# A change to a kernel

A Trainium2 kernel in raw Bass. Each change is traced through the code before it is run; then its result is given, and at the end why.

## The inputs

From the reference program:

~~~python
kernel_name = 'mk_cond_seq_d2_seqx_r2_1227d1'
~~~

The reference program's inputs, by name, type and shape:

~~~text
x: float32 [16, 512, 512]
condB_t: float32 [16]
itok_B_0_7: int32 [16]
L0_cond_W1: float32 [128, 512]
L0_cond_b1: float32 [512]
L0_cond_W2: float32 [512, 512]
L0_cond_b2: float32 [512]
L0_cond_Wsc: float32 [512, 512]
L0_cond_bsc: float32 [512]
L0_cond_Wsh: float32 [512, 512]
L0_cond_bsh: float32 [512]
L0_cond_gamma: float32 [512, 512]
L0_cond_beta: float32 [512, 512]
L0_cond_W_in: float32 [512, 512]
L0_cond_b_in: float32 [512]
L0_cond_W_out: float32 [512, 512]
L0_cond_b_out: float32 [512]
L1_cond_Wi: float32 [8, 512, 2048]
L1_cond_bi: float32 [8, 2048]
L1_cond_Wo: float32 [8, 2048, 512]
L1_cond_bo: float32 [8, 512]
L1_cond_gamma: float32 [8, 512]
L1_cond_beta: float32 [8, 512]
~~~

## The kernel

This version passes the check below. Parts that the changes do not touch are left out, as marked.

~~~python
from contextlib import ExitStack
import numpy as np
import concourse.bass as bass
from concourse import mybir
P = 128
F32 = mybir.dt.float32
F32R = mybir.dt.float32r
I32 = mybir.dt.int32
ACT = mybir.ActivationFunctionType
ALU = mybir.AluOpType
AXIS_X = mybir.AxisListType.X
B, S, D = 16, 512, 512
EMB = 128
EXPERTS, HID = 8, 2048
DC = D // P
ST = S // P
HT = HID // P
STEPS = B * HT
FIRST_PAIR = 2
# ... lines 20 to 22 left out
B1, B2, BSC, BSH, BIN, BOUT = (i * DC for i in range(6))
TURN_1 = 6.28125
TURN_2 = round((2 * np.pi - TURN_1) * 2**20) / 2**20
# ... lines 26 to 48 stand in the diff
        yield b - 1
def const_columns():
    half = EMB // 2
    step = np.float32(-np.log(10000.0) / (half - 1))
    freq = np.exp((np.arange(half, dtype=np.float32) * step).astype(np.float64)).astype(np.float32)
# ... lines 54 to 60 stand in the diff
        def sb(name, shape, dt=F32):
            return ctx.enter_context(nc.sbuf_tensor(name, shape, dt))
        def ps(name):
# ... lines 64 to 71 stand in the diff
        work = sb("work", [P, DC, S])
        h_hi = sb("h_hi", [P, DC, S], F32R)
        h_lo = sb("h_lo", [P, DC, S], F32R)
        x2_hi = [sb(f"x2_hi{n}", [P, DC, S], F32R) for n in range(2)]
        x2_lo = [sb(f"x2_lo{n}", [P, DC, S], F32R) for n in range(2)]
        NSTAGE = 3
        stage = sb("stage", [P, NSTAGE, 2, 2, 512])
        NWI, NWO = 2, 3
# ... lines 80 to 83 left out
        g_sb = sb("g_sb", [P, 2, S])
        NG = 3
        g_hi = sb("g_hi", [P, NG, S], F32R)
        g_lo = sb("g_lo", [P, NG, S], F32R)
# ... lines 88 to 90 left out
        bi_sb = sb("bi_sb", [P, 2, HT + DC])
        cc = sb("cc", [P, 3])
        table_use = sb("table_use", [P, 1])
        small_sb = sb("small_sb", [P, 6 * DC])
        idx = sb("idx", [1, B], I32)
# ... lines 96 to 104 stand in the diff
        mv = sb("mv", [P, 2, 2])
        mv_all = sb("mv_all", [P, 2, P, 2])
        mean_bn = sb("mean_bn", [P, 2, 6])
# ... lines 108 to 113 left out
        dev = sb("dev", [P, 2, 2])
        bn_r = sb("bn_r", [P, ST, 6])
        mv_r = sb("mv_r", [P, ST, 2])
# ... lines 117 to 130 stand in the diff
        ld_x = [sem("ld_x0"), sem("ld_x1")]
        ld_stage = [sem(f"ld_stage{n}") for n in range(NSTAGE)]
        ld_bi = [sem("ld_bi0"), sem("ld_bi1")]
        ld_rows = sem("ld_rows")
        st_y = sem("st_y")
        s_enc = sem("s_enc")
        s_sin = sem("s_sin")
# ... lines 138 to 144 stand in the diff
        s_dev, s_mean0, s_sq, s_var0 = sem("s_dev"), sem("s_mean0"), sem("s_sq"), sem("s_var0")
        s_half = sem("s_half")
        s_bn = sem("s_bn")
        s_mv = sem("s_mv")
# ... lines 149 to 158 left out
        s_a = sem("s_a")
# ... lines 160 to 169 left out
        s_r, s_rbn, s_rmv, s_rcen, s_rout = (sem(f"s_r{n}") for n in ("", "bn", "mv", "cen", "out"))
        s_rve, s_rstd = sem("s_rve"), sem("s_rstd")
        ticks = range(STEPS + LAG)
# ... lines 173 to 175 left out
            return mean_var(b, which)[:, 0:1]
        def rstd(b, which):
            return rstd_all[:, 2 * (b % 2) + which:2 * (b % 2) + which + 1]
        def block_bank(b, which, m):
            return blk_ps[m % 2] if b else out_acc[m]
        stat_bank = [out_acc[DC - 1], out_acc[0]]
        block = ctx.enter_context(nc.Block())
        @block.sync
        def _(sp):
            chunked = "(c p) n -> p c n"
# ... lines 186 to 210 stand in the diff
                  .then_inc(ld_x[b % 2], 16)
# ... lines 212 to 218 stand in the diff
                sp.dma_start(stage[:, slot].rearrange("p a b n -> p (a b n)"), src) \
                  .then_inc(ld_stage[slot], 16)
            def load_bi(b, expert):
                if b >= 2:
                    sp.wait_ge(s_ghi, HT * (b - 1))
                    sp.wait_ge(s_bo, DC * (b - 1))
                sp.dma_start(bi_sb[:, b % 2, :], expert_bi[bass.ds(expert, 1)]
                             .rearrange("e p n -> p (e n)")).then_inc(ld_bi[b % 2], 16)
            def load_rows(b, expert):
                if b >= 1:
                    sp.wait_ge(s_rout, ST * b)
                sp.dma_start(rows[:, :, :].rearrange("p a n -> p (a n)"),
                             expert_rows[bass.ds(expert, 1), :].to_broadcast([P, 2 * D])) \
                  .then_inc(ld_rows, 16)
            def store_y(b):
                sp.wait_ge(s_rout, ST * (b + 1))
                sp.dma_start(y[b].rearrange("(s p) n -> p s n", p=P), r_sb[:, :, :]) \
                  .then_inc(st_y, 16)
            expert = sp.value_load(idx[0:1, 0:1], min_val=0, max_val=EXPERTS - 1)
            per = HT // 2
            load_bi(0, expert)
            for b in range(B):
                for j in range(per):
# ... lines 242 to 246 left out
                    if j == 4 and b + 2 < B:
                        load_x(b + 2)
                row_expert = expert
                if b + 1 < B:
                    expert = sp.value_load(idx[0:1, b + 1:b + 2], min_val=0, max_val=EXPERTS - 1)
                    load_bi(b + 1, expert)
            store_y(B - 2)
            load_rows(B - 1, row_expert)
            for s in range(ST):
                sp.wait_ge(s_rout, ST * (B - 1) + s + 1)
                sp.dma_start(y[B - 1, s * P:(s + 1) * P, :], r_sb[:, s, :]).then_inc(st_y, 16)
# ... lines 258 to 266 stand in the diff
            def keep_warm(bank, n):
                for _ in range(n):
                    pe.matmul(bank[:, :], zeros[:, 0:P], zeros, start=True, stop=True)
            def average_of(which, col, src):
                cols = src.shape[1]
# ... lines 272 to 298 stand in the diff
                return last
            def block_products(b, which, m, c):
                cols = slice(m * P, (m + 1) * P)
# ... lines 302 to 310 stand in the diff
                        pe.wait_ge(s_hlo, DC * turn_of(b, which) + c + 1)
                    last = block_products(b, which, m, c)
                    if c == DC - 1:
                        last.then_inc(s_blk, 1)
            def block_tile(b, which, m):
                if m >= 2:
                    pe.wait_ge(s_x2 if which else s_a, DC * b + m - 1)
                elif which:
                    pe.wait_ge(s_a, DC * b + m + 3)
                else:
                    pe.wait_ge(s_x2, DC * (b - 1) + m + 3)
                for c in range(DC):
                    if m == 0:
                        pe.wait_ge(s_hlo, DC * turn_of(b, which) + c + 1)
                    last = block_products(b, which, m, c)
                last.then_inc(s_blk, 1)
            def up(k):
                b, i = divmod(k, HT)
# ... lines 329 to 331 left out
                for c in range(DC):
                    if i == 0:
                        pe.wait_ge(s_x2lo, DC * b + c + 1)
                    last = three(hid_ps[k % 2][:, :], (wi_hi[:, k % NWI, c, :], wi_lo[:, k % NWI, c, :]),
                                 (x2_hi[b % 2][:, c, :], x2_lo[b % 2][:, c, :]),
                                 start=(c == 0), stop=(c == DC - 1))
                last.then_inc(s_up, 1)
            def down(k, tiles=range(ST)):
                b, i = divmod(k, HT)
                pe.wait_ge(s_wolo, k + 1)
                pe.wait_ge(s_glo, k + 1)
                for s in tiles:
                    if i == 0 and b >= 1:
                        pe.wait_ge(s_r, ST * (b - 1) + s + 1)
                    cols = slice(s * P, (s + 1) * P)
                    last = three(out_acc[s][:, :], (g_hi[:, k % NG, cols], g_lo[:, k % NG, cols]),
                                 (wo_hi[:, k % NWO, :], wo_lo[:, k % NWO, :]),
                                 start=(i == 0), stop=(i == HT - 1))
# ... lines 350 to 371 stand in the diff
                if 0 <= k - LAG < STEPS - LAG:
                    down(k - LAG).then_inc(s_down, 1)
            for s in range(ST):
                for k in range(STEPS - LAG, STEPS):
                    last = down(k, [s])
            last.then_inc(s_down, LAG)
        @block.scalar
        def _(act):
            def copy(out, in_):
                return act.activation(out, in_, ACT.Copy)
            def load_table(function):
                act.activation(table_use[:, :], cc[:, 0:1], function)
# ... lines 384 to 394 stand in the diff
            def wi_hi_part(k):
                slot = k // 2 % NSTAGE
                act.wait_ge(ld_stage[slot], 16 * (k // 2 // NSTAGE + 1))
                if k >= NWI:
                    act.wait_ge(s_up, k - NWI + 1)
                copy(wi_hi[:, k % NWI].rearrange("p c n -> p (c n)"), stage[:, slot, k % 2, 0, :]) \
                    .then_inc(s_wihi, 1)
            def wo_hi_part(k):
# ... lines 403 to 405 left out
                copy(wo_hi[:, k % NWO, :], stage[:, slot, k % 2, 1, :]).then_inc(s_wohi, 1)
            def gelu(k):
                b, i = divmod(k, HT)
# ... lines 409 to 413 left out
                act.activation(g_sb[:, k % 2, :], hid_ps[k % 2][:, :], ACT.Gelu,
                               bias=bi_sb[:, b % 2, i:i + 1]).then_inc(s_gelu, 1)
                if k >= NG:
                    act.wait_ge(s_down, k - NG + 1)
                act.activation(g_hi[:, k % NG, :], hid_ps[k % 2][:, :], ACT.Gelu,
# ... lines 419 to 424 stand in the diff
            def h_hi_part(b, which, c):
                if turn_of(b, which):
                    act.wait_ge(s_blk, DC * turn_of(b, which))
                act.wait_ge(s_silu, DC * turn_of(b, which) + c + 1)
                copy(h_hi[:, c, :], work[:, c, :]).then_inc(s_hhi, 1)
            def a_evac(b, m):
                act.wait_ge(s_blk, DC * turn_of(b, 0) + m + 1)
                act.activation(work[:, m, :], block_bank(b, 0, m)[:, :], ACT.Identity,
                               bias=small_sb[:, BIN + m:BIN + m + 1]).then_inc(s_a, 1)
            def x2_hi_part(b, m):
                if m == 0 and b >= 2:
                    act.wait_ge(s_up, HT * (b - 1))
                act.wait_ge(s_x2, DC * b + m + 1)
                copy(x2_hi[b % 2][:, m, :], x_sb[b % 2][:, m, :]).then_inc(s_x2hi, 1)
            def bo_part(b, m):
                act.wait_ge(s_x2lo, DC * b + m + 1)
                if m == 0:
                    act.wait_ge(ld_bi[b % 2], 16 * (b // 2 + 1))
                xm = x_sb[b % 2][:, m, :]
                act.activation(xm, xm, ACT.Identity, bias=bi_sb[:, b % 2, HT + m:HT + m + 1]) \
                   .then_inc(s_bo, 1)
            def norm_end(b, which, chunks=range(DC)):
# ... lines 447 to 482 stand in the diff
                    for b, _ in block_a_due(k, silu_at):
                        for c in range(DC):
                            silu(b, which, c)
# ... lines 486 to 503 stand in the diff
                dve.bn_stats(bn[:, m, :], src[:, m, :]).then_inc(s_bn, 1)
                if m == DC - 1:
                    dve.wait_ge(s_bn, DC * (turn + 1))
                    dve.bn_aggr(mv[:, which, :], bn[:, :, :]).then_inc(s_mv, 1)
            def totals(b, which):
                turn = turn_of(b, which) - 2
                both = mv_all[:, which, :, :]
                dve.wait_ge(ld_mv, 16 * (turn + 1))
                dve.bn_stats(mean_bn[:, which, :], both[:, :, 0]).then_inc(s_mean_bn, 1)
                dve.tensor_reduce(var_sum[:, which:which + 1], both[:, :, 1], AXIS_X, ALU.add) \
                   .then_inc(s_var_sum, 1)
                dve.wait_ge(s_mean_bn, turn + 1)
                dve.bn_aggr(mean_var(b, which), mean_bn[:, which, :]).then_inc(s_mean, 1)
            def first_mean(which):
                bank = stat_bank[which]
                dve.wait_ge(s_avg, 2 * which + 1)
                dve.tensor_tensor(dev[:, which, 0:1], mv[:, which, 0:1], bank[:, 0:1], ALU.subtract) \
                   .then_inc(s_dev, 1)
                dve.tensor_copy(mean(0, which), bank[:, 0:1]).then_inc(s_mean0, 1)
                dve.wait_ge(s_dev, which + 1)
                dve.scalar_tensor_tensor(out=dev[:, which, 1:2], in0=dev[:, which, 0:1],
                                         scalar=dev[:, which, 0:1], in1=mv[:, which, 1:2],
                                         op0=ALU.mult, op1=ALU.add).then_inc(s_sq, 1)
            def first_var(which):
                dve.wait_ge(s_avg, 2 * which + 2)
                dve.tensor_scalar(mean_var(0, which)[:, 1:2], stat_bank[which][:, 1:2], EPS_A, None,
                                  ALU.add).then_inc(s_var0, 1)
            def centre(b, which, c):
                if b == 0:
                    dve.wait_ge(s_mean0, which + 1)
# ... lines 534 to 553 stand in the diff
                lo_part(h_lo[:, c, :], work[:, c, :], h_hi[:, c, :]).then_inc(s_hlo, 1)
            def x2_evac(b, m):
                dve.wait_ge(s_blk, DC * turn_of(b, 1) + m + 1)
                xm = x_sb[b % 2][:, m, :]
                bank = block_bank(b, 1, m)
                dve.scalar_tensor_tensor(out=xm, in0=bank[:, :],
                                         scalar=small_sb[:, BOUT + m:BOUT + m + 1], in1=xm,
                                         op0=ALU.add, op1=ALU.add).then_inc(s_x2, 1)
            def x2_lo_part(b, m):
                dve.wait_ge(s_x2hi, DC * b + m + 1)
                lo_part(x2_lo[b % 2][:, m, :], x_sb[b % 2][:, m, :], x2_hi[b % 2][:, m, :]) \
                    .then_inc(s_x2lo, 1)
            def turn(b, q):
# ... lines 567 to 572 left out
                src = quad(x_sb[b % 2], h).rearrange("p c (t q j) -> p c t q j", q=P // BLOCK, j=BLOCK)
                dst = quad(x2_turned, s).rearrange("p t (c q j) -> p c t q j", q=P // BLOCK, j=BLOCK)
                dve.transpose(dst[:, :, :, h, :], src[:, :, :, s, :]).then_inc(s_turn, 1)
# ... lines 576 to 578 left out
            def wi_lo_part(k):
                dve.wait_ge(s_wihi, k + 1)
                lo_part(wi_lo[:, k % NWI].rearrange("p c n -> p (c n)"),
                        stage[:, k // 2 % NSTAGE, k % 2, 0, :],
                        wi_hi[:, k % NWI].rearrange("p c n -> p (c n)")).then_inc(s_wilo, 1)
            def wo_lo_part(k):
                dve.wait_ge(s_wohi, k + 1)
                lo_part(wo_lo[:, k % NWO, :], stage[:, k // 2 % NSTAGE, k % 2, 1, :],
                        wo_hi[:, k % NWO, :]).then_inc(s_wolo, 1)
            def r_evac(b, s):
# ... lines 589 to 593 left out
                else:
                    dve.wait_ge(s_down, HT * (b + 1))
# ... lines 596 to 603 left out
            def r_centre(b, s):
                dve.wait_ge(ld_rows, 16 * (b + 1))
                dve.wait_ge(s_rmv, ST * b + s + 1)
                dve.scalar_tensor_tensor(out=r_sb[:, s, :], in0=r_sb[:, s, :],
                                         scalar=mv_r[:, s, 0:1], in1=rows[:, 0, :],
                                         op0=ALU.subtract, op1=ALU.mult).then_inc(s_rcen, 1)
            def r_out(b, s):
                dve.wait_ge(s_rstd, ST * b + s + 1 if b == B - 1 else ST * (b + 1))
                dve.wait_ge(s_rcen, ST * b + s + 1)
                dve.scalar_tensor_tensor(out=r_sb[:, s, :], in0=r_sb[:, s, :],
                                         scalar=rstd_r[:, s:s + 1], in1=rows[:, 1, :],
                                         op0=ALU.mult, op1=ALU.add).then_inc(s_rout, 1)
            dve.memset(minus_half[:, :], -0.5).then_inc(s_half, 1)
            dve.memset(average[:, :], 1.0 / P).then_inc(s_average, 1)
            dve.wait_ge(ld_t, 32)
            ang, tmp, turns, red = (enc[:, n, :] for n in range(4))
            dve.tensor_scalar(ang, t_sb[:, :], 5000.0, cc[:, 0:1], ALU.mult, ALU.mult).then_inc(s_enc, 1)
            dve.wait_ge(s_enc, 1)
            dve.tensor_scalar(tmp, ang, float(1 / (2 * np.pi)), cc[:, 1:2], ALU.mult, ALU.add) \
               .then_inc(s_enc, 1)
            dve.wait_ge(s_enc, 2)
            dve.tensor_scalar(turns, tmp, ROUND, ROUND, ALU.add, ALU.subtract).then_inc(s_enc, 1)
            for n, (part, src) in enumerate(((TURN_1, ang), (TURN_2, red), (TURN_3, red))):
                dve.wait_ge(s_enc, 3 + n)
                dve.scalar_tensor_tensor(out=red, in0=turns, scalar=-part, in1=src,
                                         op0=ALU.mult, op1=ALU.add).then_inc(s_enc, 1)
            dve.wait_ge(s_enc, 6)
# ... lines 631 to 699 stand in the diff
                    for m in range(DC):
                        stats(b, 0, m)
                for which, (totals_at, centre_at, affine_at, split_at) in enumerate(
                        ((X_TOTALS, X_CENTRE, X_AFFINE, X_SPLIT), (A_TOTALS, A_CENTRE, A_AFFINE, A_SPLIT))):
                    for b, _ in block_a_due(k, totals_at):
                        totals(b, which)
                    for stage_at, stage_of in ((centre_at, centre), (affine_at, affine),
                                               (split_at, h_lo_part)):
# ... lines 708 to 714 stand in the diff
                        turn(k // HT, q)
                for stage_at, stages in ((R_STATS, (r_stats, r_mean_var)),
# ... lines 717 to 721 left out
            for i in range(ST + 2):
                if i < ST:
                    r_evac(B - 1, i)
                    r_stats(B - 1, i)
                    r_mean_var(B - 1, i)
                if 1 <= i <= ST:
                    r_centre(B - 1, i - 1)
                if i >= 2:
                    r_out(B - 1, i - 2)
        @block.gpsimd
# ... lines 732 to 738 stand in the diff
                pool.dma_start(mv_all[:, which, :, :].rearrange("p a n -> p (a n)"),
                               mv_dram[turn:turn + 1, :].to_broadcast([P, 2 * P])) \
                    .then_inc(ld_mv, 16)
# ... lines 742 to 746 left out
            def norm_rstd(b, which):
                turn = turn_of(b, which) - 2
                pool.wait_ge(s_var_sum, turn + 1)
                pool.tensor_scalar(var_part[:, 0:1], var_sum[:, which:which + 1], 1.0 / P, EPS_A,
                                   ALU.mult, ALU.add).then_inc(s_ve, 1)
                pool.wait_ge(s_mean, turn + 1)
                pool.wait_ge(s_ve, turn + 1)
                pool.tensor_tensor(var_part[:, 1:2], var_part[:, 0:1], mean_var(b, which)[:, 1:2],
                                   ALU.add).then_inc(s_ve2, 1)
                pool.wait_ge(s_ve2, turn + 1)
                power(b, which, var_part[:, 1:2])
            def norm_stats(b, which):
                spread(b, which)
                norm_rstd(b, which)
            def row_stats(b, s, n=1):
                pool.wait_ge(s_rmv, ST * b + s + n)
                pool.tensor_scalar(ve_r[:, s:s + n], mv_r[:, s:s + n, 1], 1.0, EPS_B, ALU.mult, ALU.add) \
                    .then_inc(s_rve, n)
# ... lines 765 to 788 stand in the diff
                row_stats(B - 1, s)
def pack_experts(Wi, Wo):
    wi = Wi.reshape(EXPERTS, DC, P, HT, P).transpose(0, 3, 2, 1, 4).reshape(EXPERTS, HT, P, D)
    wo = Wo.reshape(EXPERTS, HT, P, D)
    both = np.concatenate([wi, wo], axis=3).reshape(EXPERTS, HT // 2, 2, P, 2 * D)
    return np.ascontiguousarray(both.transpose(0, 1, 3, 2, 4).reshape(EXPERTS, HT // 2, P, 4 * D))
def kernel(**inputs):
    import concourse.bacc as bacc
    from concourse.bass_utils import run_bass_kernel_spmd
    a = {name: np.asarray(value) for name, value in inputs.items()}
    A = {name[8:]: value for name, value in a.items() if name.startswith("L0_cond_")}
    E = {name[8:]: value for name, value in a.items() if name.startswith("L1_cond_")}
    def columns(v):
        return v.reshape(-1, P).T
    arrays = {
        "xT": a["x"].transpose(0, 2, 1),
        "t": a["condB_t"],
        "itok": a["itok_B_0_7"],
# ... lines 807 to 814 stand in the diff
                                     E["bo"].reshape(EXPERTS, DC, P).transpose(0, 2, 1)], axis=2),
        "expert_rows": np.concatenate([E["gamma"], E["beta"]], axis=1),
    }
    arrays = {f"in_{name}": np.ascontiguousarray(value) for name, value in arrays.items()}
    nc = bacc.Bacc("TRN2", target_bir_lowering=False, num_devices=1)
    args = {name[3:]: nc.dram_tensor(name, value.shape, mybir.dt.from_np(value.dtype),
                                     kind="ExternalInput").ap() for name, value in arrays.items()}
    args["y"] = nc.dram_tensor("out_y", (B, S, D), F32, kind="ExternalOutput").ap()
    args["mv_dram"] = nc.dram_tensor("mv_dram", (2 * B, 2 * P), F32, kind="Internal").ap()
    build(nc, **args)
    result = run_bass_kernel_spmd(nc, [arrays], core_ids=[0])
    return result.results[0]["out_y"]
~~~

## The check

Each version is built for the chip and then run in the instruction-level simulator with its race detector on. The run must end, and the outputs must be finite and agree with the reference within bounds. A version can fail by a data race, a semaphore race, a deadlock, NaN or inf, wrong values, a read of memory that it has not written, or a refusal by the build. The simulator fills memory that was never written with NaN and refuses most reads of bytes that still belong to an earlier tile.

## Change 1, to the kernel above

~~~diff
--- before.py
+++ after.py
@@ -26,23 +26,27 @@
 TURN_3 = float(2 * np.pi - TURN_1 - TURN_2)
 ROUND = float(3 << 22)
 PI_BELOW = 3.1415925
-X_STATS, X_TOTALS, X_CENTRE, X_AFFINE, X_SILU, X_SPLIT, W_IN_AT = -3, -1, -1, 0, 0, 1, 2
-A_TOTALS, A_CENTRE, A_AFFINE, A_SILU, A_SPLIT, W_OUT_AT = 7, 8, 9, 9, 10, 11
-BO_AT = 15
+X_STATS, X_TOTALS, X_CENTRE, X_AFFINE, X_SILU, X_SPLIT, W_IN = range(7)
+A_TOTALS, A_CENTRE, A_AFFINE, A_SILU, A_SPLIT, W_OUT, BO = range(7, 14)
+STAGE_AT = {X_STATS: (-3,), X_TOTALS: (-1,), X_CENTRE: (-1,), X_AFFINE: (0,), X_SILU: (0,),
+            X_SPLIT: (1,), W_IN: (2, 3, 4, 5),
+            A_TOTALS: (7,), A_CENTRE: (8,), A_AFFINE: (9,), A_SILU: (9,), A_SPLIT: (10,),
+            W_OUT: (11, 12, 13, 14), BO: (15,)}
+STAGE_AT_1 = STAGE_AT | {X_STATS: (), X_TOTALS: (1,), X_CENTRE: (1,), X_AFFINE: (2,),
+                         X_SILU: (3,), X_SPLIT: (4,), W_IN: (5, 5, 6, 6), A_TOTALS: (8,)}
+BO_FIRST = 1
 R_EVAC, R_STATS, R_CENTRE, R_OUT = 2, 6, 11, 12
 TURN_AT = {2: (0, 1), 3: (1, 6), 4: (6, 11), 5: (11, 16)}
 BLOCK = 32
+WIDE = 112
 QUADS = [(h, s) for h in range(P // BLOCK) for s in range(P // BLOCK)]
-STATS_TURN = [0, 2, 1] + list(range(3, 2 * B))
-def stats_turn(b, which):
-    return STATS_TURN[2 * b + which]
 def turn_of(b, which):
     return 2 * b + which
-def block_a_due(k, at, tiles=1):
-    for m in range(tiles):
-        b, rest = divmod(k - at - m, HT)
-        if rest == 0 and 1 <= b + 1 < B:
-            yield b + 1, m
+def block_a_due(k, stage):
+    for b in range(1, B):
+        for m, at in enumerate((STAGE_AT_1 if b == 1 else STAGE_AT)[stage]):
+            if k == HT * (b - 1) + at:
+                yield b, m
 def last_norm_due(k, at):
     b, rest = divmod(k - at, HT)
     if rest == 0 and 0 <= b - 1 < B - 1:
@@ -54,7 +58,7 @@
     turns = np.repeat(np.float32([0.0, 0.25]), half)
     radians = np.repeat(np.float32([0.0, np.pi / 2]), half)
     return np.stack([np.concatenate([freq, freq]), turns, radians], axis=1).astype(np.float32)
-def build(nc, xT, t, itok, consts, small, W1, W2, Wsc, Wsh, gammaT, betaT, W_in, W_out,
+def build(nc, xT, t, itok, consts, small, W1, W2, cond_w, affine, W_in, W_out,
           expert_w, expert_bi, expert_rows, mv_dram, y):
     ctx = ExitStack()
     with ctx:
@@ -64,8 +68,7 @@
             return ctx.enter_context(nc.psum_tensor(name, [P, 512], F32))
         def sem(name):
             return ctx.enter_context(nc.semaphore(name))
-        gamma_sb = sb("gamma_sb", [P, DC, S])
-        beta_sb = sb("beta_sb", [P, DC, S])
+        affine_sb = sb("affine_sb", [P, DC, 2, S])
         w_hi = [sb(f"w{n}_hi", [P, DC, D], F32R) for n in range(2)]
         w_lo = [sb(f"w{n}_lo", [P, DC, D], F32R) for n in range(2)]
         x_sb = [sb(f"x{n}", [P, DC, S]) for n in range(2)]
@@ -96,9 +99,8 @@
         t_sb = sb("t_sb", [P, B])
         enc = sb("enc", [P, 4, B])
         enc_sin = sb("enc_sin", [P, B])
-        m1 = sb("m1", [P, DC, BLOCK])
-        m2 = sb("m2", [P, DC, BLOCK])
-        mlp_turned = [sb(f"mlp_turned{n}", [P, DC, BLOCK]) for n in range(3)]
+        m1 = sb("m1", [P, DC, WIDE])
+        m2 = sb("m2", [P, DC, WIDE])
         scale_sb = sb("scale_sb", [P, DC, B])
         shift_sb = sb("shift_sb", [P, DC, B])
         bn = sb("bn", [P, DC, 6])
@@ -117,14 +119,17 @@
         ve_r = sb("ve_r", [P, ST])
         rstd_r = sb("rstd_r", [P, ST])
         w1_raw = g_sb[:, 0, :]
-        w2_raw, wsc_raw, wsh_raw = (
-            stage[:, n].rearrange("p a b n -> p (a b) n") for n in range(3))
+        w2_raw = stage[:, 0].rearrange("p a b n -> p (a b) n")
+        def cond_raw(m):
+            return stage[:, 1 + m // 2, m % 2].rearrange("p k (c n) -> p k c n", n=P)
         w_raw = [r_sb, x2_turned]
         out_acc = [ps(f"out_acc{n}") for n in range(ST)]
         hid_ps = [ps(f"hid_ps{n}") for n in range(2)]
         blk_ps = [ps(f"blk_ps{n}") for n in range(2)]
-        ld_small, ld_t, ld_w1, ld_w2, ld_wsc, ld_wsh = (
-            sem(f"ld_{n}") for n in ("small", "t", "w1", "w2", "wsc", "wsh"))
+        ld_small, ld_idx, ld_t, ld_w1, ld_w2 = (
+            sem(f"ld_{n}") for n in ("small", "idx", "t", "w1", "w2"))
+        ld_cond = [sem(f"ld_cond{m}") for m in range(DC)]
+        ld_first = [sem(f"ld_first{c}") for c in range(DC)]
         ld_affine = [sem(f"ld_affine{c}") for c in range(DC)]
         ld_w_in = [sem(f"ld_w_in{c}") for c in range(DC)]
         ld_w_out = sem("ld_w_out")
@@ -138,7 +143,6 @@
         s_mm1, s_mm2, s_mmsc, s_mmsh = (sem(f"s_mm{n}") for n in ("1", "2", "sc", "sh"))
         s_m1, s_m2, s_cond = sem("s_m1"), sem("s_m2"), sem("s_cond")
         s_pad = sem("s_pad")
-        s_mturn = sem("s_mturn")
         s_zero, s_average = sem("s_zero"), sem("s_average")
         s_whi, s_wlo = sem("s_whi"), [sem("s_wlo0"), sem("s_wlo1")]
         s_avg = sem("s_avg")
@@ -186,25 +190,31 @@
             sp.dma_start(t_sb[:, :], t.partition_broadcast(P)).then_inc(ld_t, 16)
             sp.dma_start(cc[:, :], consts).then_inc(ld_t, 16)
             sp.dma_start(w1_raw, W1).then_inc(ld_w1, 16)
+            sp.dma_start(small_sb[:, :], small).then_inc(ld_small, 16)
             def load_whole(dst, src, done):
                 sp.dma_start(dst[:, :, :], src.rearrange(chunked, p=P)).then_inc(done, 16)
-            def load_chunk(c, *parts):
-                for dst, src, done in parts:
-                    sp.dma_start(dst[:, c, :], src[c * P:(c + 1) * P, :]).then_inc(done[c], 16)
-            load_whole(x_sb[0], xT[0], ld_x[0])
-            sp.dma_start(small_sb[:, :], small).then_inc(ld_small, 16)
-            sp.dma_start(idx[:, :], itok.rearrange("(a b) -> a b", a=1)).then_inc(ld_small, 16)
+            def load_cond(m):
+                sp.dma_start(cond_raw(m), cond_w[m].rearrange("p (k c n) -> p k c n", k=2, n=P)) \
+                  .then_inc(ld_cond[m], 16)
+            def load_layer(c):
+                sp.dma_start(affine_sb[:, c], affine[c].rearrange("p (a n) -> p a n", a=2)) \
+                  .then_inc(ld_affine[c], 16)
+                sp.dma_start(w_raw[0][:, c, :], W_in[c * P:(c + 1) * P, :]).then_inc(ld_w_in[c], 16)
             load_whole(w2_raw, W2, ld_w2)
-            load_chunk(0, (gamma_sb, gammaT, ld_affine), (beta_sb, betaT, ld_affine))
-            load_whole(wsc_raw, Wsc, ld_wsc)
-            load_whole(wsh_raw, Wsh, ld_wsh)
-            load_chunk(0, (w_raw[0], W_in, ld_w_in))
-            for c in range(1, DC):
-                load_chunk(c, (gamma_sb, gammaT, ld_affine), (beta_sb, betaT, ld_affine),
-                           (w_raw[0], W_in, ld_w_in))
+            for c in range(DC):
+                sp.dma_start(x_sb[0][:, c, :], xT[0, c * P:(c + 1) * P, :]).then_inc(ld_first[c], 16)
+            load_cond(0)
+            load_layer(0)
+            load_cond(1)
+            load_cond(2)
+            load_layer(1)
+            load_cond(3)
+            load_layer(2)
+            load_layer(3)
             load_whole(w_raw[1], W_out, ld_w_out)
+            sp.dma_start(idx[:, :], itok.rearrange("(a b) -> a b", a=1)).then_inc(ld_idx, 16)
             load_whole(x_sb[1], xT[1], ld_x[1])
-            sp.wait_ge(ld_small, 32)
+            sp.wait_ge(ld_idx, 16)
             def load_x(b):
                 sp.wait_ge(s_turn, len(QUADS) * (b - 1))
                 sp.dma_start(x_sb[b % 2][:, :, :], xT[b].rearrange(chunked, p=P)) \
@@ -212,7 +222,10 @@
             def load_pair(p, expert):
                 slot = p % NSTAGE
                 if p < NSTAGE:
-                    sp.wait_ge((s_mm2, s_mmsc, s_mmsh)[p], 1)
+                    if p:
+                        sp.wait_ge(s_mmsh, 2 * p)
+                    else:
+                        sp.wait_ge(s_mm2, DC)
                 else:
                     sp.wait_ge(s_wolo, 2 * (p - NSTAGE) + 2)
                 src = expert_w[bass.ds(expert, 1), p % (HT // 2)].rearrange("e p n -> p (e n)")
@@ -258,9 +271,9 @@
             sp.wait_ge(st_y, 16 * (B - 1 + ST))
         @block.tensor
         def _(pe):
-            def layer(bank, src, w):
+            def group(bank, m, w, src):
                 for c in range(DC):
-                    last = pe.matmul(bank[0:BLOCK, :], src[:, c, :], w[:, c, :],
+                    last = pe.matmul(bank[:, m * WIDE:(m + 1) * WIDE], w[:, c, :], src[:, c, :],
                                      start=(c == 0), stop=(c == DC - 1))
                 return last
             zeros = x2_hi[0][:, 0, :]
@@ -272,27 +285,36 @@
                 pe.matmul(stat_bank[which][:, col:col + cols], average[:, :], src,
                           start=True, stop=True).then_inc(s_avg, 1)
             pe.wait_ge(s_zero, 1)
-            keep_warm(hid_ps[0], 10)
+            keep_warm(hid_ps[0], 12)
             pe.wait_ge(ld_w1, 16)
             pe.wait_ge(s_sin, 1)
             for m in range(DC):
                 last = pe.matmul(blk_ps[0][:, m * B:(m + 1) * B], w1_raw[:, m * P:(m + 1) * P],
                                  enc_sin[:, :], start=True, stop=True)
             last.then_inc(s_mm1, 1)
+            keep_warm(hid_ps[0], 5)
+            pe.wait_ge(s_pad, 1)
+            pe.wait_ge(ld_w2, 16)
+            pe.wait_ge(s_m1, DC)
+            for m in range(DC):
+                group(blk_ps[1], m, w2_raw[:, :, m * P:(m + 1) * P], m1).then_inc(s_mm2, 1)
             pe.wait_ge(s_average, 1)
             pe.wait_ge(s_mv, 1)
             average_of(0, 0, mv[:, 0, 0:1])
-            pe.wait_ge(ld_w2, 16)
-            pe.wait_ge(s_pad, 1)
-            pe.wait_ge(s_m1, DC)
-            layer(blk_ps[1], m1, w2_raw).then_inc(s_mm2, 1)
+            pe.wait_ge(s_pad, 2)
+            pe.wait_ge(s_m2, DC)
+            def scale_of(m):
+                pe.wait_ge(ld_cond[m], 16)
+                group(hid_ps[0], m, cond_raw(m)[:, 0], m2).then_inc(s_mmsc, 1)
+            def shift_of(m):
+                group(hid_ps[1], m, cond_raw(m)[:, 1], m2).then_inc(s_mmsh, 1)
+            scale_of(0)
             pe.wait_ge(s_sq, 1)
             average_of(0, 1, dev[:, 0, 1:2])
-            pe.wait_ge(s_m2, 1)
-            pe.wait_ge(ld_wsc, 16)
-            layer(hid_ps[0], m2, wsc_raw).then_inc(s_mmsc, 1)
-            pe.wait_ge(ld_wsh, 16)
-            layer(hid_ps[1], m2, wsh_raw).then_inc(s_mmsh, 1)
+            shift_of(0)
+            for m in (1, 2):
+                scale_of(m)
+                shift_of(m)
             def three(dst, w, xs, start=False, stop=False):
                 for i, (wp, xp) in enumerate(((0, 0), (0, 1), (1, 0))):
                     last = pe.matmul(dst, w[wp], xs[xp], start=start and i == 0, stop=stop and i == 2)
@@ -302,9 +324,7 @@
                 return three(block_bank(b, which, m)[:, :],
                              (w_hi[which][:, c, cols], w_lo[which][:, c, cols]),
                              (h_hi[:, c, :], h_lo[:, c, :]), start=(c == 0), stop=(c == DC - 1))
-            def first_block(b, which):
-                order = [(m, c) for c in range(DC // 2) for m in range(DC)] + \
-                        [(m, c) for m in range(DC) for c in range(DC // 2, DC)]
+            def first_block(b, which, order):
                 for m, c in order:
                     if m == 0:
                         pe.wait_ge(s_wlo[which], c + 1)
@@ -350,22 +370,23 @@
                     if i == HT - 1 and s < ST - 1:
                         last.then_inc(s_acc, 1)
                 return last
-            keep_warm(out_acc[0], 6)
-            for _ in range(4):
-                pe.matmul(out_acc[0][:, 0:256], zeros[:, 0:P], zeros[:, 0:256], start=True, stop=True)
-            first_block(0, 0)
+            first_block(0, 0, [(m, 0) for m in range(DC)])
+            scale_of(DC - 1)
+            shift_of(DC - 1)
+            first_block(0, 0, [(m, c) for c in range(1, DC) for m in range(DC)])
+            keep_warm(blk_ps[1], 8)
+            pe.wait_ge(s_mv, turn_of(0, 1) + 1)
+            average_of(1, 0, mv[:, 1, 0:1])
             keep_warm(blk_ps[1], 4)
-            pe.wait_ge(s_mv, stats_turn(0, 1) + 1)
-            average_of(1, 0, mv[:, 1, 0:1])
-            keep_warm(blk_ps[1], 3)
             pe.wait_ge(s_sq, 2)
             average_of(1, 1, dev[:, 1, 1:2])
-            keep_warm(blk_ps[1], 10)
-            first_block(0, 1)
+            keep_warm(blk_ps[1], 16)
+            first_block(0, 1, [(m, c) for c in range(DC // 2) for m in range(DC)] +
+                        [(m, c) for m in range(DC) for c in range(DC // 2, DC)])
             for k in ticks:
-                for b, m in block_a_due(k, W_IN_AT, DC):
+                for b, m in block_a_due(k, W_IN):
                     block_tile(b, 0, m)
-                for b, m in block_a_due(k, W_OUT_AT, DC):
+                for b, m in block_a_due(k, W_OUT):
                     block_tile(b, 1, m)
                 if 0 <= k < STEPS:
                     up(k)
@@ -384,11 +405,22 @@
             act.wait_ge(s_enc, 8)
             act.activation(enc_sin[:, :], enc[:, 3, :], ACT.Sin).then_inc(s_sin, 1)
             load_table(ACT.Silu)
-            act.wait_ge(ld_small, 32)
+            act.wait_ge(ld_small, 16)
             act.wait_ge(s_mm1, 1)
             for m in range(DC):
                 act.activation(m1[:, m, 0:B], blk_ps[0][:, m * B:(m + 1) * B], ACT.Silu,
                                bias=small_sb[:, B1 + m:B1 + m + 1]).then_inc(s_m1, 1)
+            def cond_part(out, bank, m, bias_col):
+                return act.activation(out, bank[:, m * WIDE:m * WIDE + B], ACT.Identity,
+                                      bias=small_sb[:, bias_col + m:bias_col + m + 1])
+            for m in range(DC):
+                act.wait_ge(s_mm2, m + 1)
+                cond_part(m2[:, m, 0:B], blk_ps[1], m, B2).then_inc(s_m2, 1)
+            def scale_shift(m):
+                act.wait_ge(s_mmsc, m + 1)
+                cond_part(scale_sb[:, m, :], hid_ps[0], m, BSC).then_inc(s_cond, 1)
+                act.wait_ge(s_mmsh, m + 1)
+                cond_part(shift_sb[:, m, :], hid_ps[1], m, BSH).then_inc(s_cond, 1)
             def w_hi_part(n, c):
                 act.wait_ge(ld_w_out if n else ld_w_in[c], 16)
                 copy(w_hi[n][:, c, :], w_raw[n][:, c, :]).then_inc(s_whi, 1)
@@ -419,6 +451,7 @@
                                bias=bi_sb[:, b % 2, i:i + 1]).then_inc(s_ghi, 1)
             def silu(b, which, c):
                 at = work[:, c, :]
+                act.wait_ge(s_cond, 2 * (c + 1) if turn_of(b, which) == 0 else 2 * DC)
                 act.wait_ge(s_aff, DC * turn_of(b, which) + c + 1)
                 act.activation(at, at, ACT.Silu, scale=scale_sb[:, c, b:b + 1],
                                bias=shift_sb[:, c, b:b + 1]).then_inc(s_silu, 1)
@@ -447,36 +480,38 @@
                 for c in chunks:
                     silu(b, which, c)
                     h_hi_part(b, which, c)
-            for c in range(2):
+            for c in range(DC):
                 w_hi_part(0, c)
-            act.wait_ge(s_cond, 2)
-            for c in range(DC):
+                scale_shift(c)
                 norm_end(0, 0, [c])
-                if c + 2 < DC:
-                    w_hi_part(0, c + 2)
-            for c in range(DC):
+            for c in range(DC // 2):
                 w_hi_part(1, c)
             for m in range(DC):
                 a_evac(0, m)
+            for c in range(DC // 2, DC):
+                w_hi_part(1, c)
             for k in range(FIRST_PAIR):
                 wi_hi_part(k)
                 wo_hi_part(k)
             norm_end(0, 1)
+            load_table(ACT.Gelu)
             for m in range(DC):
                 x2_hi_part(0, m)
-            for m in range(DC):
-                bo_part(0, m)
-            load_table(ACT.Gelu)
             for k in ticks:
+                if k == 1:
+                    wi_hi_part(k + 1)
                 if 0 <= k - 1 < STEPS:
                     gelu(k - 1)
-                if FIRST_PAIR <= k + 1 < STEPS:
+                if FIRST_PAIR < k + 1 < STEPS:
                     wi_hi_part(k + 1)
                 if FIRST_PAIR <= k < STEPS:
                     wo_hi_part(k)
-                for b, m in block_a_due(k, W_OUT_AT, DC):
+                for b, m in block_a_due(k, W_OUT):
                     x2_hi_part(b, m)
-                for b, _ in block_a_due(k, BO_AT):
+                if k == BO_FIRST:
+                    for m in range(DC):
+                        bo_part(0, m)
+                for b, _ in block_a_due(k, BO):
                     for m in range(DC):
                         bo_part(b, m)
                 for which, (silu_at, split_at) in enumerate(((X_SILU, X_SPLIT), (A_SILU, A_SPLIT))):
@@ -486,18 +521,20 @@
                     for b, _ in block_a_due(k, split_at):
                         for c in range(DC):
                             h_hi_part(b, which, c)
-                for b, m in block_a_due(k, W_IN_AT, DC):
+                for b, m in block_a_due(k, W_IN):
                     a_evac(b, m)
         @block.vector
         def _(dve):
             def lo_part(out, full, hi):
                 return dve.tensor_tensor(out, full, hi.bitcast(F32), ALU.subtract)
             def stats(b, which, m):
-                turn = stats_turn(b, which)
-                if which == 0:
-                    dve.wait_ge(ld_x[b % 2], 16 * (b // 2 + 1))
+                turn = turn_of(b, which)
+                if which:
+                    dve.wait_ge(s_a, DC * b + m + 1)
+                elif b == 0:
+                    dve.wait_ge(ld_first[m], 16)
                 else:
-                    dve.wait_ge(s_a, DC * b + m + 1)
+                    dve.wait_ge(ld_x[b % 2], 16 * ((b + 1) // 2))
                 if turn >= 1:
                     dve.wait_ge(s_mv, turn)
                 src = work if which else x_sb[b % 2]
@@ -534,20 +571,20 @@
                 else:
                     dve.wait_ge(s_mean, turn_of(b, which) - 1)
                 if (b, which) == (0, 0):
-                    dve.wait_ge(ld_affine[c], 32)
+                    dve.wait_ge(ld_affine[c], 16)
                 else:
                     dve.wait_ge(s_hlo, DC * turn_of(b, which))
                 src = work if which else x_sb[b % 2]
                 dve.scalar_tensor_tensor(out=work[:, c, :], in0=src[:, c, :],
                                          scalar=mean(b, which),
-                                         in1=gamma_sb[:, c, :], op0=ALU.subtract, op1=ALU.mult) \
+                                         in1=affine_sb[:, c, 0, :], op0=ALU.subtract, op1=ALU.mult) \
                    .then_inc(s_cen, 1)
             def affine(b, which, c):
                 at = work[:, c, :]
                 dve.wait_ge(s_stat, turn_of(b, which) + 1)
                 dve.wait_ge(s_cen, DC * turn_of(b, which) + c + 1)
                 dve.scalar_tensor_tensor(out=at, in0=at, scalar=rstd(b, which),
-                                         in1=beta_sb[:, c, :], op0=ALU.mult, op1=ALU.add) \
+                                         in1=affine_sb[:, c, 1, :], op0=ALU.mult, op1=ALU.add) \
                    .then_inc(s_aff, 1)
             def h_lo_part(b, which, c):
                 dve.wait_ge(s_hhi, DC * turn_of(b, which) + c + 1)
@@ -631,69 +668,63 @@
             dve.tensor_scalar(tmp, red, cc[:, 2:3], PI_BELOW, ALU.add, ALU.min).then_inc(s_enc, 1)
             dve.wait_ge(s_enc, 7)
             dve.tensor_scalar(red, tmp, -PI_BELOW, None, ALU.max).then_inc(s_enc, 1)
-            def layer_out(n, bank, done, out, bias_col):
-                dve.wait_ge(done, 1)
-                cols = out.shape[2]
-                src = bank[0:BLOCK, :].rearrange("p (m q j) -> p m q j", q=P // BLOCK, j=BLOCK)
-                for q in range(P // BLOCK):
-                    dve.transpose(mlp_turned[n][BLOCK * q:BLOCK * (q + 1), :, :], src[:, :, q, :]) \
-                       .then_inc(s_mturn, 1)
-                dve.wait_ge(s_mturn, P // BLOCK * (n + 1))
-                bias = small_sb[:, bias_col:bias_col + DC].unsqueeze(2).to_broadcast([P, DC, cols])
-                return dve.tensor_tensor(out[:, :, :], mlp_turned[n][:, :, 0:cols], bias, ALU.add)
-            def norm_middle(which, first=0):
-                for c in range(DC + 1):
-                    if first <= c < DC:
-                        centre(0, which, c)
-                        affine(0, which, c)
-                    if c >= 1:
-                        h_lo_part(0, which, c - 1)
             def w_lo_part(n, c):
                 dve.wait_ge(s_whi, DC * n + c + 1)
                 lo_part(w_lo[n][:, c, :], w_raw[n][:, c, :], w_hi[n][:, c, :]).then_inc(s_wlo[n], 1)
             for m in range(DC):
                 stats(0, 0, m)
             first_mean(0)
-            dve.wait_ge(ld_small, 32)
-            layer_out(0, blk_ps[1], s_mm2, m2, B2).then_inc(s_m2, 1)
             first_var(0)
-            centre(0, 0, 0)
-            affine(0, 0, 0)
-            layer_out(1, hid_ps[0], s_mmsc, scale_sb, BSC).then_inc(s_cond, 1)
-            layer_out(2, hid_ps[1], s_mmsh, shift_sb, BSH).then_inc(s_cond, 1)
-            norm_middle(0, first=1)
             for c in range(DC):
-                w_lo_part(1, c)
+                centre(0, 0, c)
+                affine(0, 0, c)
+                w_lo_part(0, c)
+                h_lo_part(0, 0, c)
+            w_lo_part(1, 0)
+            w_lo_part(1, 1)
+            for m in range(DC):
+                stats(0, 1, m)
+            w_lo_part(1, 2)
+            first_mean(1)
+            w_lo_part(1, 3)
+            first_var(1)
+            centre(0, 1, 0)
+            centre(0, 1, 1)
+            affine(0, 1, 0)
+            affine(0, 1, 1)
+            centre(0, 1, 2)
+            h_lo_part(0, 1, 0)
+            affine(0, 1, 2)
+            h_lo_part(0, 1, 1)
+            centre(0, 1, 3)
+            affine(0, 1, 3)
+            h_lo_part(0, 1, 2)
+            wi_lo_part(0)
+            h_lo_part(0, 1, 3)
             for m in range(DC):
                 stats(1, 0, m)
-            for m in range(DC):
-                stats(0, 1, m)
-            first_mean(1)
-            wi_lo_part(0)
-            wo_lo_part(0)
-            first_var(1)
-            norm_middle(1)
+            dve.wait_ge(ld_small, 16)
             for m in range(DC):
                 x2_evac(0, m)
                 if m >= 1:
                     x2_lo_part(0, m - 1)
             x2_lo_part(0, DC - 1)
             wi_lo_part(1)
+            wo_lo_part(0)
             wo_lo_part(1)
-            totals(1, 0)
-            for c in range(DC):
-                centre(1, 0, c)
             for k in ticks:
                 for b in last_norm_due(k, R_EVAC):
                     for s in range(ST):
                         r_evac(b, s)
+                if k == 1:
+                    wi_lo_part(k + 1)
                 if 0 <= k - 1 < STEPS:
                     gelu_lo_part(k - 1)
-                if FIRST_PAIR <= k + 1 < STEPS:
+                if FIRST_PAIR < k + 1 < STEPS:
                     wi_lo_part(k + 1)
                 if FIRST_PAIR <= k < STEPS:
                     wo_lo_part(k)
-                for b, m in block_a_due(k, W_OUT_AT, DC):
+                for b, m in block_a_due(k, W_OUT):
                     x2_evac(b, m)
                     x2_lo_part(b, m)
                 for b, _ in block_a_due(k, X_STATS):
@@ -708,7 +739,7 @@
                         for b, _ in block_a_due(k, stage_at):
                             for c in range(DC):
                                 stage_of(b, which, c)
-                for b, m in block_a_due(k, W_IN_AT, DC):
+                for b, m in block_a_due(k, W_IN):
                     stats(b, 1, m)
                 if 0 <= k < STEPS and k % HT in TURN_AT:
                     for q in range(*TURN_AT[k % HT]):
@@ -732,7 +763,7 @@
         def _(pool):
             def spread(b, which):
                 turn = turn_of(b, which) - 2
-                pool.wait_ge(s_mv, stats_turn(b, which) + 1)
+                pool.wait_ge(s_mv, turn_of(b, which) + 1)
                 pool.dma_start(mv_dram[turn].rearrange("(p a) -> p a", a=2), mv[:, which, :]) \
                     .then_inc(st_mv, 16)
                 pool.wait_ge(st_mv, 16 * (turn + 1))
@@ -765,24 +796,19 @@
                 pool.wait_ge(s_rve, ST * b + s + n)
                 pool.tensor_tensor(rstd_r[:, s:s + n], ve_r[:, s:s + n], minus_half[:, 0:n], ALU.pow) \
                     .then_inc(s_rstd, n)
-            def w_lo_part(c):
-                pool.wait_ge(s_whi, c + 1)
-                pool.tensor_tensor(w_lo[0][:, c, :], w_raw[0][:, c, :], w_hi[0][:, c, :].bitcast(F32),
-                                   ALU.subtract).then_inc(s_wlo[0], 1)
             pool.memset(x2_hi[0][:, 0, :].bitcast(F32), 0.0).then_inc(s_zero, 1)
             pool.memset(m1[:, :, B:], 0.0).then_inc(s_pad, 1)
+            pool.memset(m2[:, :, B:], 0.0).then_inc(s_pad, 1)
             pool.wait_ge(s_half, 1)
             first_rstd(0)
-            for c in range(DC):
-                w_lo_part(c)
-            spread(1, 0)
             first_rstd(1)
-            norm_rstd(1, 0)
+            norm_stats(1, 0)
             for k in ticks:
                 for b, _ in block_a_due(k, X_STATS):
                     norm_stats(b, 0)
-                for b, _ in block_a_due(k, W_IN_AT + DC - 1):
-                    norm_stats(b, 1)
+                for b, m in block_a_due(k, W_IN):
+                    if m == DC - 1:
+                        norm_stats(b, 1)
                 for b in last_norm_due(k, R_STATS):
                     row_stats(b, 0, ST)
             for s in range(ST):
@@ -807,8 +833,11 @@
         "consts": const_columns(),
         "small": np.concatenate([columns(A[n]) for n in ("b1", "b2", "bsc", "bsh", "b_in", "b_out")],
                                 axis=1),
-        "W1": A["W1"], "W2": A["W2"], "Wsc": A["Wsc"], "Wsh": A["Wsh"],
-        "gammaT": A["gamma"].T, "betaT": A["beta"].T,
+        "W1": A["W1"], "W2": A["W2"],
+        "cond_w": np.stack([A["Wsc"], A["Wsh"]]).reshape(2, DC, P, DC, P).transpose(3, 2, 0, 1, 4)
+                    .reshape(DC, P, 2 * DC * P),
+        "affine": np.stack([A["gamma"].T, A["beta"].T]).reshape(2, DC, P, S).transpose(1, 2, 0, 3)
+                    .reshape(DC, P, 2 * S),
         "W_in": A["W_in"], "W_out": A["W_out"],
         "expert_w": pack_experts(E["Wi"], E["Wo"]),
         "expert_bi": np.concatenate([E["bi"].reshape(EXPERTS, HT, P).transpose(0, 2, 1),
~~~

### Trace

**Step 1. The hunks in order.**
- Tables: `STAGE_AT` replaces the tick constants and `STAGE_AT_1` gives b=1 its own ticks. `stats_turn` is gone and `WIDE = 112` is new.
- SBUF: `affine_sb` [P,4,2,512] replaces gamma and beta. `m1` and `m2` grow to [P,4,112], and `mlp_turned` goes.
- Staging: `cond_raw(m)` lies in stage slots 1 and 2. New semaphores are `ld_idx`, `ld_cond`, `ld_first`.
- SP: new load order. `load_pair` waits on `s_mm2` 4, or `s_mmsh` 2 or 4.
- PE: `group` writes 112 columns per m of `blk_ps[1]`, `hid_ps[0]` and `hid_ps[1]`, with an increment per m. `first_block` takes an order.
- ACT: evacuates the MLP banks per m, and `bo_part(0)` moves to k=1.
- DVE: `layer_out` is gone, the prologue is reordered, and all w_lo work is here.
- Pool: a second pad memset, no w_lo work, and `norm_stats(1, 0)`.
- Host: packs `cond_w` and `affine`.

**Step 2. Host layouts.** `cond_w` reshapes to (k,c,p,m,n) and transposes (3,2,0,1,4) to (m,p,k,c,n). The load reads `p (k c n)`, which is the same. `affine` becomes (c,p,a,s) and is read as `a=2`. Group m computes W[:, m block].T @ src, so features land on partitions, as the `[P,1]` bias from `small_sb` needs.

**Step 3. Space.** m1 and m2 go from 512 to 1792 B each (+2560), and three turned tiles leave (−1536), so growth is 1024 B. Taking the unprinted wi/wo tiles (8+12 KiB) and r_sb, x2_turned and rows (8+8+4 KiB) at the shapes their uses imply, the large tiles make 204800 B. Small tiles: bi/cc/table/small/idx 336; t/enc/sin 384; m1 and m2 3584; scale and shift 512; bn/mv/mv_all/mean_bn 2208; the unprinted statistics tiles and average about 592; the rest 176. That is 7792, for a total of about 212592 B against about 212,800 (about 208 KiB). It fits by about 200 B, with little room for padding. The allocation lines are partly left out, so no refusal can be shown.

**Step 4. Pads.** Pool issues `m1[:, :, B:]` then `m2[:, :, B:]`. PE waits `s_pad` 1, then 2. ACT writes 0:16 of each m, covered by `s_m1` 4 and `s_m2` 4. All 112 columns have a writer before `group` reads them.

**Step 5. Do staged weights get overwritten early?** Pair 0 waits `s_mm2` 4 (all W2 groups). Pair 1 (slot 1, m=0,1) waits `s_mmsh` 2, and shift_of(1) follows scale_of(1) on PE. Pair 2 waits 4. Matmuls complete in order, so these waits cover the reads.

**Step 6. x load counts.** b=0 waits `ld_first[m]`. For b=1, 2, 3, 4 the targets 16*((b+1)//2) are 16, 16, 32, 32. ld_x[1] gets 16 from x[1] and ld_x[0] gets its first 16 from x[2], so the counts match.

**Step 7. Prologue cycle?** For chunk 3, ACT waits `s_mmsh` 4, and PE gives it after `first_block` c=0, which needs only `s_wlo[0]` 1 and `s_hlo` 1. DVE makes both in its first trip. W_out parts: ACT gives w_hi(1,0..1), then a_evac needs `s_blk` 4, then w_hi(1,2..3). DVE's w_lo(1,2) comes after its stats, which need only `s_a`. There is no cycle. `s_whi` order is 0..3 then 4..7, as waited.

**Step 8. first_block split.** c=0 starts out_acc[0..3]. scale_of(3) and shift_of(3) use hid banks. c=1..3 continue, and `s_blk` rises at c=3 for m=0..3. No start touches out_acc in between.

**Step 9. Second norm on DVE.** centre 0,1, affine 0,1, centre 2, affine 2, centre 3, affine 3 keeps `s_cen` and `s_aff` in chunk order. h_lo(0,1,0) waits `s_hhi` 5, given by ACT after `s_aff` 5. mv turns are (0,0),(0,1),(1,0) = 0,1,2, the DVE order. Pool's spread(1,0) waits 3, and first_rstd(1) precedes it without needing it.

**Step 10. Ticks for b=1.** Totals and centre at 1, affine 2, silu 3, split 4, W_IN at 5,5,6,6. Tile 2 at k=6 waits `s_a` 5, from a_evac(1,0) at k=5. Pool's norm_stats(1,1) fires at k=6 for m=3, and totals come at k=8. For b=2 W_IN falls at 18..21; for b=15, at 226..229. `wi_hi_part(2)` at k=1 waits `s_up` 1, which up(0) gives.

**Step 11. bo_part(0) after gelu(0).** Its `ld_bi` wait no longer precedes gelu(0), which reads `bi_sb`. The opening waits of `gelu` are left out, so this stays open. x2_evac's `small_sb` read is covered by the new `dve.wait_ge(ld_small, 16)`.

**Step 12. May ACT read a bank PE is still writing?** PE runs `group(blk_ps[1], m, ...).then_inc(s_mm2, 1)` for m=0..3 with no wait between groups. ACT runs `act.wait_ge(s_mm2, m + 1)` and reads `blk_ps[1]` columns 112m..112m+15. After m=0, `s_mm2` is 1: ACT reads bytes 0..63 while PE writes group 1 at bytes 448..895, in the same bank and all quadrants. The bytes are disjoint. The bank is not.

**Step 13. Is there another edge?** PE's next wait on this reader is `s_m2` 4, after all four groups. Nothing holds group 1 behind the m=0 read. The Trainium skill's PSUM page says TensorE writes and ScalarE reads must be kept apart per bank × quadrant, disjoint columns included, or PSUM_COLLISION is raised and reads may be wrong. The removed code incremented once, after a whole layer.

**Step 14. Same shape elsewhere.** ACT's read of `hid_ps[0]` for m=0 after `s_mmsc` 1 is unordered with scale_of(1), and `hid_ps[1]` likewise. The m1 evacuation is clean: `s_mm1` rises once, and the next five warm matmuls go to `hid_ps[0]`.

**Step 15. Weighing.** Byte ranges, counts and order hold in the printed code. Two doubts stay open: the tight space total and the unseen waits of `gelu`. The earliest concrete fault is the unordered PE write and ACT read in bank `blk_ps[1]`, met right after the first W2 group. A detector working at bank granularity should report it; one comparing bytes only would let it through. The forecast is a PSUM bank conflict, with moderate confidence.

Verdict before the run: it fails with a data race (chance of passing: 46 in 100).

### Result

The version failed with a data race.

~~~text
PsumBankConflict: PSUM bank conflict (core 0): Activation READ(blk_ps1) and the earlier PE WRITE(blk_ps1) both use PSUM bank 7, partitions 0-31, and nothing orders them: the earlier instruction is PE instruction #35 and engine Activation is only synchronized with PE instructions through #25.
Prior Instruction I-1301 :  PE Matmult out=[dt.float32@blk_ps1_set+336:[[512, 128], [1, 112]]] in=[dt.float32@m1_set+112:[[448, 128], [1, 112]], dt.float32@stage_set+896:[[6144, 128], [1, 128]]] start_tensor_calc=False stop_tensor_calc=False tile_size=(128, 128) tile_position=(0, 0) 
Current Instruction I-10485 : ACT Activation wait:S[s_mm2]>=1 out=[dt.float32@m2_set:[[448, 128], [1, 16]]] in=[dt.float32@blk_ps1_set:[[512, 128], [1, 16]], dt.float32@small_sb_set+4:[[24, 128], [1, 1]], 1, 0] func=ActivationFunctionType.Identity  update:S[s_m2]++1
~~~

## Trying a fix

Step 12 found this: PE #35, I-1301, writes `blk_ps1` from byte 448 (its `m1` offset is 112) while I-10485 reads after `s_mm2` 1, covering PE only through #25. Step 14's `hid_ps` groups share it. Evacuation must follow all W2 groups; later condition groups must await `s_cond`.

~~~diff
--- before.py
+++ after.py
@@ -306,6 +306,10 @@
             def scale_of(m):
                 pe.wait_ge(ld_cond[m], 16)
+                if m:
+                    pe.wait_ge(s_cond, 2 * m - 1)
                 group(hid_ps[0], m, cond_raw(m)[:, 0], m2).then_inc(s_mmsc, 1)
             def shift_of(m):
+                if m:
+                    pe.wait_ge(s_cond, 2 * m)
                 group(hid_ps[1], m, cond_raw(m)[:, 1], m2).then_inc(s_mmsh, 1)
             scale_of(0)
@@ -415,5 +419,5 @@
                                       bias=small_sb[:, bias_col + m:bias_col + m + 1])
             for m in range(DC):
-                act.wait_ge(s_mm2, m + 1)
+                act.wait_ge(s_mm2, DC)
                 cond_part(m2[:, m, 0:B], blk_ps[1], m, B2).then_inc(s_m2, 1)
             def scale_shift(m):
~~~

`s_mm2` 4 ends every write to `blk_ps[1]` before ACT reads. `s_cond` counts 2m-1 and 2m are the scale and shift reads of m-1, so both `hid_ps` banks alternate safely. Waiting for four condition groups on ACT would deadlock, since group 3 follows `first_block`; these PE waits need only earlier chunks. The risk is a hidden second fault, chiefly the unseen waits of `gelu` on `bi_sb`; a pass is still more likely. Chance of passing: 76 in 100.

The patched version passed the check.

The run confirms the patched version in the simulator; it was not run on a chip. One number is wrong: I-1301 writes `blk_ps1_set+336`, byte 1344, not 448; `m1_set+112` is chunk 1 of the source. The patch cures the fault. It gives up overlap of `m2` evacuation with the W2 groups, and holds later condition groups behind ACT's reads. No run tested the `s_cond` waits alone. The `s_mm2` 4 wait covers the writes of the W2 groups only; the later `keep_warm(blk_ps[1], ...)` matmuls also write that bank, and they follow PE's wait for `s_m2` 4.

## Why change 1 failed

The rule that decides is in the Trainium skill's PSUM page: two engines must be ordered per bank × quadrant, not per byte. Before the change, one increment followed a whole `layer`, and `layer_out` waited for it.

By the same page the fault is real on a chip: if the two accesses overlap in time, PSUM_COLLISION is raised and the read can return wrong data. Chip behaviour here was not run.

The trace in hindsight. The forecast was right, and steps 12 and 13 decided it. Step 12 illustrated the overlap with group 1; the reported write belongs to group 3, which the same reasoning covers. The result settles the space doubt of step 3: the kernel was built and reached the race check. The unseen opening waits of `gelu` in step 11 rest on left-out lines; the patched version leaves them alone and shows no fault there in the simulator. Step 14's second place, `hid_ps[0]` and `hid_ps[1]`, was not the reported pair; the patched version orders it by waits on `s_cond`.

To carry over. When one completion increment per layer is split into one per column group, check that every write of the matmul engine to the PSUM bank and quadrants being read is ordered either before the read or after it. Disjoint columns of one bank and quadrant do not separate two engines.
